# A change to a kernel

A Trainium2 kernel in Tile for eight cores. Each change is traced through the code before it is run; then its result is given, and at the end why.

## The inputs

From the reference program:

~~~python
kernel_name = 'mk_xattn_ffn_d1_seqx_r4_7722c1'
~~~

The reference program's inputs, by name, type and shape, before any split over the cores:

~~~text
x: bfloat16 [32, 128, 256]
ctx_512: bfloat16 [32, 128, 128]
L0_xattn_Wq: bfloat16 [256, 256]
L0_xattn_bq: bfloat16 [256]
L0_xattn_Wk: bfloat16 [128, 256]
L0_xattn_bk: bfloat16 [256]
L0_xattn_Wv: bfloat16 [128, 256]
L0_xattn_bv: bfloat16 [256]
L0_xattn_Wo: bfloat16 [256, 256]
L0_xattn_bo: bfloat16 [256]
L0_ffn_router_w: bfloat16 [256, 8]
L0_ffn_router_b: bfloat16 [8]
L0_ffn_routed_w1: bfloat16 [8, 256, 128]
L0_ffn_routed_w3: bfloat16 [8, 256, 128]
L0_ffn_routed_w2: bfloat16 [8, 128, 256]
L0_ffn_shared_w1: bfloat16 [2, 256, 128]
L0_ffn_shared_w3: bfloat16 [2, 256, 128]
L0_ffn_shared_w2: bfloat16 [2, 128, 256]
~~~

## The kernel

This version passes the check below.

~~~python
import concourse.bass as bass
import concourse.tile as tile
from concourse import mybir
from concourse.libnrt import PhysicalAddress, get_dma_mask_from_physical, logical_to_physical_core_id
from concourse.masks import make_identity
NCORE = 8
F32 = mybir.dt.float32
BF = mybir.dt.bfloat16
FP = mybir.dt.float16
U32 = mybir.dt.uint32
I32 = mybir.dt.int32
ACT = mybir.ActivationFunctionType
ALU = mybir.AluOpType
ET = mybir.EngineType
NH = 16
DK = 16
EPS = 1e-5
def input_shard_spec():
    rows = (("core_a", "core_b", "hbm"), None, None)
    return {"x": rows, "ctx_512": rows}
def kernel(tc: tile.TileContext, ins: dict, outs: list) -> None:
    nc = tc.nc
    out = outs[0]
    x_d, ctx_d = ins["x"], ins["ctx_512"]
    V, S, G, T, SP = nc.vector, nc.scalar, nc.gpsimd, nc.tensor, nc.sync
    with (
        tc.sbuf_pool(name="const", bufs=1) as cp,
        tc.sbuf_pool(name="work", bufs=1) as wk,
        tc.sbuf_pool(name="ring", bufs=4) as rg,
        tc.tile_pool(name="ps_s", bufs=4, space=bass.MemoryType.PSUM) as ps_s,
        tc.tile_pool(name="ps_w", bufs=2, space=bass.MemoryType.PSUM) as ps_w,
        tc.tile_pool(name="ps_a", bufs=1, space=bass.MemoryType.PSUM) as ps_a,
    ):
        xs = cp.tile([128, 4, 256], BF, name="xs")
        cs = cp.tile([128, 4, 128], BF, name="cs")
        wq = cp.tile([128, 2, 256], BF, name="wq")
        wkk = cp.tile([128, 256], BF, name="wkk")
        wv = cp.tile([128, 256], BF, name="wv")
        wo = cp.tile([128, 2, 256], BF, name="wo")
        rw = cp.tile([128, 2, 8], BF, name="rw")
        w1 = cp.tile([128, 10, 2, 128], BF, name="w1")
        w3 = cp.tile([128, 10, 2, 128], BF, name="w3")
        w2 = cp.tile([128, 10, 256], BF, name="w2")
        bz = cp.tile([128, 1032], BF, name="bz")
        lands = [cp.tile([128, NCORE, n, 256], BF, name="land%d" % n) for n in (3, 1)]
        res = cp.tile([128, 4, 256], BF, name="res")
        idb = cp.tile([128, 128], BF, name="idb")
        idf = cp.tile([128, 128], FP, name="idf")
        ones = cp.tile([128, 512], BF, name="ones")
        vaug = cp.tile([128, 4, NH, DK + 1], FP, name="vaug")
        mhalf = cp.tile([128, 4], F32, name="mhalf")
        iot = cp.tile([128, 8], F32, name="iot")
        par = cp.tile([128, 2], F32, name="par")
        pi = cp.tile([128, 1], I32, name="pi")
        pj = cp.tile([128, 1], I32, name="pj")
        gpad = cp.tile([128, 4, 128], FP, name="gpad")
        sel = cp.tile([128, 2, 128], FP, name="sel")
        actd = cp.tile([128, 2], F32, name="actd")
        ctT = wk.tile([128, 4, 128], BF, name="ctT")
        ke = [wk.tile([128, 2, 512], FP, name="ke%d" % p) for p in range(2)]
        qT = wk.tile([128, 4, 2, 128], FP, name="qT")
        rza = wk.tile([128, 4, NH], F32, name="rza")
        xn2T = wk.tile([128, 2, 512], FP, name="xn2T")
        gb = wk.tile([128, 8, 512], FP, name="gb")
        acc = ps_a.tile([128, 4, 256], F32, name="acc")
        xr = x_d.rearrange("b p d -> p b d")
        def wview(n):
            return ins[n].rearrange("e (p k) h -> p e k h", k=2)
        with tc.manual_schedule(engines={ET.PE, ET.Activation, ET.DVE, ET.Pool, ET.SP}):
            SP.dma_start(out=xs[:, 0:2, :], in_=xr[:, 0:2, :])
            S.dma_start(out=cs[:], in_=ctx_d.rearrange("b p d -> (b p) d").rearrange("(p j) d -> p j d", j=4))
            V.memset(ones[:], 1.0)
            make_identity(nc, idb[:])
            V.memset(bz[:].bitcast(F32), 0.0)
            S.dma_start(out=wkk[:], in_=ins["L0_xattn_Wk"][:, :])
            SP.dma_start(out=wq[:], in_=ins["L0_xattn_Wq"].rearrange("(p k) n -> p k n", k=2))
            def bias(eng, i, n, w=256):
                eng.dma_start(out=bz[0:1, i * 256:i * 256 + w], in_=ins[n][:].unsqueeze(0))
            bias(S, 1, "L0_xattn_bk")
            bias(S, 0, "L0_xattn_bq")
            SP.dma_start(out=wv[:], in_=ins["L0_xattn_Wv"][:, :])
            bias(SP, 2, "L0_xattn_bv")
            SP.dma_start(out=xs[:, 2:4, :], in_=xr[:, 2:4, :])
            SP.dma_start(out=wo[:], in_=ins["L0_xattn_Wo"].rearrange("(p k) n -> p k n", k=2))
            bias(SP, 3, "L0_xattn_bo")
            bias(SP, 4, "L0_ffn_router_b", 8)
            SP.dma_start(out=rw[:], in_=ins["L0_ffn_router_w"].rearrange("(p k) e -> p k e", k=2))
            SP.dma_start(out=w1[:, 8:10], in_=wview("L0_ffn_shared_w1"))
            SP.dma_start(out=w3[:, 8:10], in_=wview("L0_ffn_shared_w3"))
            SP.dma_start(out=w2[:, 8:10], in_=ins["L0_ffn_shared_w2"].rearrange("e p d -> p e d"))
            SP.dma_start(out=w1[:, 0:8], in_=wview("L0_ffn_routed_w1"))
            SP.dma_start(out=w3[:, 0:8], in_=wview("L0_ffn_routed_w3"))
            SP.dma_start(out=w2[:, 0:8], in_=ins["L0_ffn_routed_w2"].rearrange("e p d -> p e d"))
            wm = ps_w.tile([128, 512], F32, name="wm", tag="w")
            for _ in range(7):
                T.matmul(wm[:], lhsT=ones[:, 0:128], rhs=ones[:], start=True, stop=True)
            S.activation(actd[:], wm[:, 0:2], ACT.Exp, scale=0.0)
            V.memset(mhalf[:], -0.5)
            V.memset(vaug[:, :, :, DK:DK + 1], 1.0)
            V.memset(gpad[:].bitcast(F32), 0.0)
            G.iota(pi[:], pattern=[[1, 1]], base=0, channel_multiplier=1)
            V.tensor_scalar(pj[:], pi[:], 4, 1, op0=ALU.logical_shift_right, op1=ALU.bitwise_and)
            V.tensor_copy(par[:, 1:2], pj[:])
            V.tensor_scalar(par[:, 0:1], par[:, 1:2], -1.0, 1.0, op0=ALU.mult, op1=ALU.add)
            G.iota(iot[:], pattern=[[1, 8]], base=0, channel_multiplier=0, allow_small_or_imprecise_dtypes=True)
            V.tensor_copy(idf[:], idb[:])
            def rstd(mv, tag):
                rs = wk.tile([128, 1], F32, name="rs" + tag)
                ve = wk.tile([128, 1], F32, name="ve" + tag)
                V.tensor_scalar(ve[:], mv[:, 1:2], EPS, None, op0=ALU.add)
                G.tensor_tensor(rs[:], ve[:], mhalf[:, 0:1], op=ALU.pow)
                return rs
            def stats(src, tag):
                st = rg.tile([128, 6], F32, name="st")
                mv = wk.tile([128, 2], F32, name="mv" + tag)
                V.bn_stats(st[:], src)
                V.bn_aggr(mv[:], st[:])
                return mv, rstd(mv, tag)
            LN = {}
            def ls(b):
                LN[b] = stats(xs[:, b, :], "a%d" % b)
            def ln(b, eng):
                mv, rs = LN[b]
                xn = rg.tile([128, 256], FP, name="xn")
                eng.tensor_scalar(xn[:], xs[:, b, :], mv[:, 0:1], rs[:, 0:1], op0=ALU.subtract, op1=ALU.mult)
                LN[b] = xn
            def lt(b):
                px = ps_w.tile([128, 2, 128], FP, name="px", tag="w")
                for k in range(2):
                    T.transpose(px[:, k, :], LN[b][:, k::2], idf[:])
                xT = rg.tile([128, 2, 128], FP, name="xT")
                V.tensor_copy(xT[:], px[:])
                LN[b] = xT
            def lq(b):
                pq = ps_w.tile([128, 2, 128], F32, name="pq", tag="w")
                for m in range(2):
                    T.matmul(pq[:, m, :], lhsT=bz[:, m * 128:(m + 1) * 128], rhs=ones[:, 0:128], start=True, stop=False)
                    for k in range(2):
                        T.matmul(pq[:, m, :], lhsT=wq[:, k, m * 128:(m + 1) * 128], rhs=LN[b][:, k, :], start=False, stop=k == 1)
                V.tensor_copy(qT[:, b], pq[:])
            def ctxt():
                pt = ps_w.tile([128, 4, 128], BF, name="pt", tag="w")
                for j in range(4):
                    T.transpose(pt[:, j, :], cs[:, j, :], idb[:])
                V.tensor_copy(ctT[:].rearrange("d b (j q) -> d b j q", j=4), pt[:].rearrange("d j (b q) -> d b j q", b=4))
            def kproj(m):
                pk = ps_s.tile([128, 512], F32, name="pk", tag="s")
                T.matmul(pk[:], lhsT=wkk[:, m * 128:(m + 1) * 128], rhs=ctT[:].rearrange("p b t -> p (b t)"), start=True, stop=False)
                T.matmul(pk[:], lhsT=bz[:, 256 + m * 128:256 + (m + 1) * 128], rhs=ones[:], start=False, stop=True)
                V.tensor_scalar(ke[0][:, m, :], pk[:], par[:, 0:1], None, op0=ALU.mult)
                S.mul(ke[1][:, m, :], pk[:], par[:, 1:2])
            def vproj(h):
                pv = ps_s.tile([128, 2, 256], F32, name="pv", tag="s")
                for j in range(2):
                    T.matmul(pv[:, j, :], lhsT=ctT[:, 2 * h + j, :], rhs=wv[:], start=True, stop=False)
                    T.matmul(pv[:, j, :], lhsT=ones[:, 0:128], rhs=bz[:, 512:768], start=False, stop=True)
                V.tensor_copy(vaug[:, 2 * h:2 * h + 2, :, 0:DK], pv[:].rearrange("p b (h d) -> p b h d", d=DK))
            ETS = {}
            def sc(b):
                ETS[b] = []
                for g in range(4):
                    ps = ps_s.tile([128, 2, 2, 128], F32, name="psc", tag="s")
                    r = slice(32 * g, 32 * g + 32)
                    for m in range(2):
                        for p in range(2):
                            T.matmul(ps[:, m, p, :], lhsT=ke[p][r, m, b * 128:(b + 1) * 128], rhs=qT[r, b, m, :], start=True, stop=True, skip_group_check=True)
                    et = rg.tile([128, 2, 2, 128], BF, name="et", bufs=8)
                    S.activation(et[:], ps[:], ACT.Exp, scale=0.25)
                    ETS[b].append(et)
            ON = {}
            def av(b):
                po = ps_w.tile([128, NH, DK + 1], F32, name="po", tag="w")
                for g in range(4):
                    for m in range(2):
                        for p in range(2):
                            hd = m * 8 + 2 * g + p
                            T.matmul(po[:, hd, :], lhsT=ETS[b][g][:, m, p, :], rhs=vaug[:, b, hd, :], start=True, stop=True, skip_group_check=True)
                V.reciprocal(rza[:, b, :], po[:, :, DK])
                on = rg.tile([128, NH, DK], FP, name="on")
                V.tensor_tensor(on[:], po[:, :, 0:DK], rza[:, b, :].unsqueeze(2).to_broadcast([128, NH, DK]), op=ALU.mult)
                ON[b] = on
            def ot(b):
                onf = ON[b][:].rearrange("p h d -> p (h d)")
                pot = ps_w.tile([128, 2, 128], FP, name="pot", tag="w")
                for k in range(2):
                    T.transpose(pot[:, k, :], onf[:, k::2], idf[:])
                oT = rg.tile([128, 2, 128], FP, name="oT")
                V.tensor_copy(oT[:], pot[:])
                ON[b] = oT
            def resid(h):
                T.matmul(acc[:, 2 * h:2 * h + 2], lhsT=idb[:], rhs=xs[:, 2 * h:2 * h + 2, :], start=True, stop=False, skip_group_check=True)
                for j in range(2):
                    T.matmul(acc[:, 2 * h + j], lhsT=ones[:, 0:128], rhs=bz[:, 768:1024], start=False, stop=False, skip_group_check=True)
            def wout(b):
                for k in range(2):
                    T.matmul(acc[:, b, :], lhsT=ON[b][:, k, :], rhs=wo[:, k, :], start=False, stop=k == 1, skip_group_check=True)
                LN[b] = stats(acc[:, b, :], "b%d" % b)
            def na(b):
                mv, rs = LN[b]
                xn2 = rg.tile([128, 256], FP, name="xn2")
                V.tensor_scalar(xn2[:], acc[:, b, :], mv[:, 0:1], rs[:, 0:1], op0=ALU.subtract, op1=ALU.mult)
                LN[b] = xn2
            def nt(b):
                px2 = ps_w.tile([128, 2, 128], FP, name="px2", tag="w")
                for k in range(2):
                    T.transpose(px2[:, k, :], LN[b][:, k::2], idf[:])
                V.tensor_copy(xn2T[:, :, b * 128:(b + 1) * 128], px2[:])
            def router1(lo, n):
                hs = slice(lo, lo + n)
                pl = ps_w.tile([128, n, 8], F32, name="pl", tag="w")
                for j in range(n):
                    T.matmul(pl[:, j, :], lhsT=ones[:, 0:128], rhs=bz[:, 1024:1032], start=True, stop=False, skip_group_check=True)
                    for k in range(2):
                        T.matmul(pl[:, j, :], lhsT=xn2T[:, k, (lo + j) * 128:(lo + j + 1) * 128], rhs=rw[:, k, :], start=False, stop=k == 1, skip_group_check=True)
                lg = rg.tile([128, n, 8], F32, name="lg")
                V.tensor_copy(lg[:], pl[:])
                mx = rg.tile([128, n, 8], F32, name="mx")
                ix = rg.tile([128, n, 8], U32, name="ix")
                for j in range(n):
                    V.max(out=mx[:, j, :], in_=lg[:, j, :])
                d = rg.tile([128, n, 1], F32, name="d")
                V.tensor_tensor(d[:], mx[:, :, 0:1], mx[:, :, 1:2], op=ALU.subtract)
                th = rg.tile([128, n, 1], F32, name="th")
                S.activation(th[:], d[:], ACT.Tanh, scale=0.5)
                for j in range(n):
                    V.max_index(ix[:, j, :], mx[:, j, :], lg[:, j, :])
                ixf = rg.tile([128, n, 2], F32, name="ixf")
                V.tensor_copy(ixf[:], ix[:, :, 0:2])
                oh = rg.tile([128, n, 2, 8], F32, name="oh")
                V.tensor_tensor(oh[:], iot[:].unsqueeze(1).unsqueeze(1).to_broadcast([128, n, 2, 8]), ixf[:].unsqueeze(3).to_broadcast([128, n, 2, 8]), op=ALU.is_equal)
                gt = rg.tile([128, n, 2], F32, name="gt")
                V.tensor_scalar(gt[:, :, 0:1], th[:], 0.5, 0.5, op0=ALU.mult, op1=ALU.add)
                V.tensor_scalar(gt[:, :, 1:2], th[:], -0.5, 0.5, op0=ALU.mult, op1=ALU.add)
                V.tensor_tensor(oh[:], oh[:], gt[:].unsqueeze(3).to_broadcast([128, n, 2, 8]), op=ALU.mult)
                gv = gpad[:, hs, :].rearrange("p n (lo c) -> p n c lo", lo=4)[:, :, 0:2, :]
                V.tensor_tensor(gv, oh[:, :, 0, :].rearrange("p n (hi lo) -> p n hi lo", lo=4), oh[:, :, 1, :].rearrange("p n (hi lo) -> p n hi lo", lo=4), op=ALU.add)
            GT = {}
            def router2(lo, n):
                pgt = ps_w.tile([128, n, 128], FP, name="pgt", tag="w")
                for j in range(n):
                    T.transpose(pgt[:, j, :], gpad[:, lo + j, :], idf[:])
                gT = rg.tile([128, n, 128], FP, name="gT")
                V.tensor_copy(gT[:], pgt[:])
                GT[lo] = gT
            def gbc(lo, n, e):
                r = slice(32 * (e % 4), 32 * (e % 4) + 32)
                pg = ps_w.tile([128, n * 128], F32, name="pg", tag="w")
                T.matmul(pg[:], lhsT=sel[r, e // 4, :], rhs=GT[lo][r].rearrange("p n t -> p (n t)"), start=True, stop=True, skip_group_check=True)
                S.copy(gb[:, e, lo * 128:(lo + n) * 128], pg[:])
            ls(0)
            ctxt()
            ln(0, V)
            lt(0)
            kproj(0)
            kproj(1)
            lq(0)
            sc(0)
            ls(1)
            ln(1, V)
            vproj(0)
            lt(1)
            lq(1)
            sc(1)
            ls(2)
            ln(2, G)
            resid(0)
            av(0)
            lt(2)
            ot(0)
            lq(2)
            vproj(1)
            wout(0)
            sc(2)
            ls(3)
            ln(3, G)
            na(0)
            av(1)
            nt(0)
            lt(3)
            ot(1)
            lq(3)
            wout(1)
            resid(1)
            sc(3)
            na(1)
            av(2)
            nt(1)
            ot(2)
            V.memset(sel[:].bitcast(F32), 0.0)
            selv = sel[:].rearrange("p hi t -> p (hi t)")
            idv = idf[:].rearrange("p (lo c) -> p lo c", lo=4)
            for hi in range(2):
                V.tensor_reduce(par[:, hi:hi + 1], idv[:, :, hi], axis=mybir.AxisListType.X, op=ALU.add)
                V.tensor_scalar(sel[:, hi, :], sel[:, hi, :], par[:, hi:hi + 1], None, op0=ALU.add)
            wout(2)
            na(2)
            nt(2)
            router1(0, 3)
            PP = {}
            def up(key, lo, n, es):
                w = n * 128
                p1 = ps_s.tile([128, len(es), w], F32, name="p1", tag="s")
                p3 = ps_s.tile([128, len(es), w], F32, name="p3", tag="s")
                for p, wt in ((p1, w1), (p3, w3)):
                    for i, e in enumerate(es):
                        for k in range(2):
                            T.matmul(p[:, i, :], lhsT=wt[:, e, k, :], rhs=xn2T[:, k, lo * 128:lo * 128 + w], start=k == 0, stop=k == 1, skip_group_check=True)
                PP[key] = (p1, p3)
            def mid(key, lo, n, es):
                w = n * 128
                p1, p3 = PP[key]
                s = rg.tile([128, len(es), w], BF, name="s")
                S.activation(s[:], p1[:], ACT.Silu)
                if es[0] < 8:
                    sg = rg.tile([128, len(es), w], BF, name="sg")
                    V.tensor_tensor(sg[:], s[:], gb[:, es[0]:es[0] + len(es), lo * 128:lo * 128 + w], op=ALU.mult)
                    s = sg
                m = rg.tile([128, len(es), w], BF, name="m")
                V.tensor_tensor(m[:], s[:], p3[:], op=ALU.mult)
                PP[key] = m
            def down(key, lo, n, es, last):
                for i, e in enumerate(es):
                    for j in range(n):
                        T.matmul(acc[:, lo + j, :], lhsT=PP[key][:, i, j * 128:(j + 1) * 128], rhs=w2[:, e, :], start=False, stop=last and i == len(es) - 1, skip_group_check=True)
            av(3)
            order = [8, 9, 0, 1, 2, 3, 4, 5, 6, 7]
            up(8, 0, 3, [8])
            mid(8, 0, 3, [8])
            ot(3)
            up(9, 0, 3, [9])
            wout(3)
            mid(9, 0, 3, [9])
            router2(0, 3)
            gbc(0, 3, 0)
            gbc(0, 3, 1)
            down(8, 0, 3, [8], False)
            na(3)
            up(0, 0, 3, [0])
            mid(0, 0, 3, [0])
            nt(3)
            down(9, 0, 3, [9], False)
            for e in range(1, 8):
                if e == 1:
                    router1(3, 1)
                if e + 1 < 8:
                    gbc(0, 3, e + 1)
                up(e, 0, 3, [e])
                mid(e, 0, 3, [e])
                down(e - 1, 0, 3, [e - 1], False)
            for e0 in (0, 4):
                pg = ps_w.tile([128, 4, 128], F32, name="pgb", tag="w")
                for lo in range(4):
                    c = 32 * lo + e0 // 4
                    T.matmul(pg[:, lo, :], lhsT=gpad[:, 3, c:c + 1].to_broadcast([128, 128]), rhs=idf[:], start=True, stop=True, skip_group_check=True)
                S.copy(gb[:, e0:e0 + 4, 384:512], pg[:])
            up(18, 3, 1, [8, 9])
            mid(18, 3, 1, [8, 9])
            down(7, 0, 3, [7], True)
            S.copy(res[:, 0, :], acc[:, 0, :])
            V.tensor_copy(res[:, 1, :], acc[:, 1, :])
            S.copy(res[:, 2, :], acc[:, 2, :])
        outr = out.rearrange("(r b) p d -> p b r d", b=4)
        def send(cc, i, lo, n):
            recv = cc.sems[i]
            for arm in tc.SwitchCoreId([ET.Pool, ET.SP], n=256):
                rank = arm.logical % NCORE
                root = arm.logical - rank
                me = arm.pa.phys
                if rank == 0:
                    total = 0
                    for r in range(1, NCORE):
                        src = logical_to_physical_core_id(root + r, arm.node_id_4, trn_type="TRN2")
                        total += bin(get_dma_mask_from_physical(src, me)).count("1")
                    if i == 0:
                        cc.wait_entry_barrier(synchronizes=[lands[0][:], lands[1][:]])
                    SP.dma_start(outr[:, lo:lo + n, 0, :], res[:, lo:lo + n, :])
                    cc.wait_inc(recv, total, acquire=[lands[i][:]])
                    for j in range(lo, lo + n):
                        SP.dma_start(outr[:, j, 1:, :], lands[i][:, 1:, j - lo, :])
                else:
                    dst = logical_to_physical_core_id(root, arm.node_id_4, trn_type="TRN2")
                    pa = PhysicalAddress.from_phys(dst, node_id=arm.node_id_4)
                    cc.remote_dma(
                        lands[i][:, rank], res[:, lo:lo + n, :], remote_sem=recv,
                        pid=pa.pnc, routing_id=pa.rid, dma_engine_mask=get_dma_mask_from_physical(me, dst),
                    )
        with tc.collective(replica_groups=[list(range(NCORE))], shared_outs=[lands[0][:], lands[1][:]], sems=2) as cc:
            send(cc, 0, 0, 3)
            with tc.manual_schedule(engines={ET.PE, ET.Activation, ET.DVE}):
                prev = (18, [8, 9])
                for e in range(0, 8, 2):
                    up(20 + e, 3, 1, [e, e + 1])
                    mid(20 + e, 3, 1, [e, e + 1])
                    down(prev[0], 3, 1, prev[1], False)
                    prev = (20 + e, [e, e + 1])
                down(prev[0], 3, 1, prev[1], True)
                S.copy(res[:, 3, 0:128], acc[:, 3, 0:128])
                V.tensor_copy(res[:, 3, 128:256], acc[:, 3, 128:256])
            send(cc, 1, 3, 1)
~~~

## The check

Each version is built for the chip and then run in the instruction-level simulator with its race detector on. The run must end, and the outputs must be finite and agree with the reference within bounds. A version can fail by a data race, a semaphore race, a deadlock, NaN or inf, wrong values, a read of memory that it has not written, or a refusal by the build. The simulator fills memory that was never written with NaN and refuses most reads of bytes that still belong to an earlier tile. Tile gives a tile its slot at its first write; tiles of one tag take their slots in the order in which the code first writes them, while other ready work may be reordered; a deadlock over slots is found when the kernel is built.

## Change 1, to the kernel above

~~~diff
--- before.py
+++ after.py
@@ -28,7 +28,8 @@
         tc.sbuf_pool(name="work", bufs=1) as wk,
         tc.sbuf_pool(name="ring", bufs=4) as rg,
         tc.tile_pool(name="ps_s", bufs=4, space=bass.MemoryType.PSUM) as ps_s,
-        tc.tile_pool(name="ps_w", bufs=2, space=bass.MemoryType.PSUM) as ps_w,
+        tc.tile_pool(name="ps_o", bufs=1, space=bass.MemoryType.PSUM) as ps_o,
+        tc.tile_pool(name="ps_w", bufs=1, space=bass.MemoryType.PSUM) as ps_w,
         tc.tile_pool(name="ps_a", bufs=1, space=bass.MemoryType.PSUM) as ps_a,
     ):
         xs = cp.tile([128, 4, 256], BF, name="xs")
@@ -42,7 +43,7 @@
         w3 = cp.tile([128, 10, 2, 128], BF, name="w3")
         w2 = cp.tile([128, 10, 256], BF, name="w2")
         bz = cp.tile([128, 1032], BF, name="bz")
-        lands = [cp.tile([128, NCORE, n, 256], BF, name="land%d" % n) for n in (3, 1)]
+        lands = [cp.tile([128, NCORE, n, 256], BF, name="land%d" % i) for i, n in enumerate((2, 1, 1))]
         res = cp.tile([128, 4, 256], BF, name="res")
         idb = cp.tile([128, 128], BF, name="idb")
         idf = cp.tile([128, 128], FP, name="idf")
@@ -54,7 +55,6 @@
         pi = cp.tile([128, 1], I32, name="pi")
         pj = cp.tile([128, 1], I32, name="pj")
         gpad = cp.tile([128, 4, 128], FP, name="gpad")
-        sel = cp.tile([128, 2, 128], FP, name="sel")
         actd = cp.tile([128, 2], F32, name="actd")
         ctT = wk.tile([128, 4, 128], BF, name="ctT")
         ke = [wk.tile([128, 2, 512], FP, name="ke%d" % p) for p in range(2)]
@@ -72,15 +72,15 @@
             V.memset(ones[:], 1.0)
             make_identity(nc, idb[:])
             V.memset(bz[:].bitcast(F32), 0.0)
+            SP.dma_start(out=xs[:, 2:4, :], in_=xr[:, 2:4, :])
             S.dma_start(out=wkk[:], in_=ins["L0_xattn_Wk"][:, :])
-            SP.dma_start(out=wq[:], in_=ins["L0_xattn_Wq"].rearrange("(p k) n -> p k n", k=2))
             def bias(eng, i, n, w=256):
                 eng.dma_start(out=bz[0:1, i * 256:i * 256 + w], in_=ins[n][:].unsqueeze(0))
+            SP.dma_start(out=wq[:], in_=ins["L0_xattn_Wq"].rearrange("(p k) n -> p k n", k=2))
             bias(S, 1, "L0_xattn_bk")
             bias(S, 0, "L0_xattn_bq")
             SP.dma_start(out=wv[:], in_=ins["L0_xattn_Wv"][:, :])
             bias(SP, 2, "L0_xattn_bv")
-            SP.dma_start(out=xs[:, 2:4, :], in_=xr[:, 2:4, :])
             SP.dma_start(out=wo[:], in_=ins["L0_xattn_Wo"].rearrange("(p k) n -> p k n", k=2))
             bias(SP, 3, "L0_xattn_bo")
             bias(SP, 4, "L0_ffn_router_b", 8)
@@ -91,55 +91,64 @@
             SP.dma_start(out=w1[:, 0:8], in_=wview("L0_ffn_routed_w1"))
             SP.dma_start(out=w3[:, 0:8], in_=wview("L0_ffn_routed_w3"))
             SP.dma_start(out=w2[:, 0:8], in_=ins["L0_ffn_routed_w2"].rearrange("e p d -> p e d"))
+            S.activation(actd[:], ones[:, 0:2], ACT.Exp, scale=0.0)
             wm = ps_w.tile([128, 512], F32, name="wm", tag="w")
             for _ in range(7):
                 T.matmul(wm[:], lhsT=ones[:, 0:128], rhs=ones[:], start=True, stop=True)
-            S.activation(actd[:], wm[:, 0:2], ACT.Exp, scale=0.0)
             V.memset(mhalf[:], -0.5)
             V.memset(vaug[:, :, :, DK:DK + 1], 1.0)
             V.memset(gpad[:].bitcast(F32), 0.0)
             G.iota(pi[:], pattern=[[1, 1]], base=0, channel_multiplier=1)
             V.tensor_scalar(pj[:], pi[:], 4, 1, op0=ALU.logical_shift_right, op1=ALU.bitwise_and)
+            G.iota(iot[:], pattern=[[1, 8]], base=0, channel_multiplier=0, allow_small_or_imprecise_dtypes=True)
+            V.tensor_copy(idf[:], idb[:])
             V.tensor_copy(par[:, 1:2], pj[:])
             V.tensor_scalar(par[:, 0:1], par[:, 1:2], -1.0, 1.0, op0=ALU.mult, op1=ALU.add)
-            G.iota(iot[:], pattern=[[1, 8]], base=0, channel_multiplier=0, allow_small_or_imprecise_dtypes=True)
-            V.tensor_copy(idf[:], idb[:])
-            def rstd(mv, tag):
-                rs = wk.tile([128, 1], F32, name="rs" + tag)
-                ve = wk.tile([128, 1], F32, name="ve" + tag)
-                V.tensor_scalar(ve[:], mv[:, 1:2], EPS, None, op0=ALU.add)
-                G.tensor_tensor(rs[:], ve[:], mhalf[:, 0:1], op=ALU.pow)
-                return rs
-            def stats(src, tag):
-                st = rg.tile([128, 6], F32, name="st")
-                mv = wk.tile([128, 2], F32, name="mv" + tag)
-                V.bn_stats(st[:], src)
-                V.bn_aggr(mv[:], st[:])
-                return mv, rstd(mv, tag)
+            def stats(srcs, tag):
+                n = len(srcs)
+                mv = wk.tile([128, n, 2], F32, name="mv" + tag)
+                sts = []
+                for src in srcs:
+                    st = rg.tile([128, 6], F32, name="st")
+                    V.bn_stats(st[:], src)
+                    sts.append(st)
+                for i in range(n):
+                    V.bn_aggr(mv[:, i, :], sts[i][:])
+                rs = wk.tile([128, n], F32, name="rs" + tag)
+                ve = wk.tile([128, n], F32, name="ve" + tag)
+                V.tensor_scalar(ve[:], mv[:, :, 1], EPS, None, op0=ALU.add)
+                G.tensor_tensor(rs[:], ve[:], mhalf[:, 0:n], op=ALU.pow)
+                return mv, rs
             LN = {}
-            def ls(b):
-                LN[b] = stats(xs[:, b, :], "a%d" % b)
-            def ln(b, eng):
-                mv, rs = LN[b]
-                xn = rg.tile([128, 256], FP, name="xn")
-                eng.tensor_scalar(xn[:], xs[:, b, :], mv[:, 0:1], rs[:, 0:1], op0=ALU.subtract, op1=ALU.mult)
-                LN[b] = xn
-            def lt(b):
-                px = ps_w.tile([128, 2, 128], FP, name="px", tag="w")
+            XN = {}
+            def ls(h):
+                LN[h] = stats([xs[:, 2 * h + j, :] for j in range(2)], "a%d" % h)
+                XN[h] = rg.tile([128, 2, 256], FP, name="xn")
+            def ln(h, j, eng):
+                mv, rs = LN[h]
+                eng.tensor_scalar(XN[h][:, j, :], xs[:, 2 * h + j, :], mv[:, j, 0:1], rs[:, j:j + 1], op0=ALU.subtract, op1=ALU.mult)
+            def lt(h):
+                px = ps_w.tile([128, 2, 2, 128], FP, name="px", tag="w")
                 for k in range(2):
-                    T.transpose(px[:, k, :], LN[b][:, k::2], idf[:])
-                xT = rg.tile([128, 2, 128], FP, name="xT")
-                V.tensor_copy(xT[:], px[:])
-                LN[b] = xT
-            def lq(b):
-                pq = ps_w.tile([128, 2, 128], F32, name="pq", tag="w")
+                    for j in range(2):
+                        T.transpose(px[:, k, j, :], XN[h][:, j, k::2], idf[:])
+                xT = rg.tile([128, 2, 256], FP, name="xT")
+                V.tensor_copy(xT[:], px[:].rearrange("p k j t -> p k (j t)"))
+                LN[h] = xT
+            def lq(h):
+                pq = ps_o.tile([128, 2, 256], F32, name="pq", tag="o")
                 for m in range(2):
-                    T.matmul(pq[:, m, :], lhsT=bz[:, m * 128:(m + 1) * 128], rhs=ones[:, 0:128], start=True, stop=False)
+                    T.matmul(pq[:, m, :], lhsT=bz[:, m * 128:(m + 1) * 128], rhs=ones[:, 0:256], start=True, stop=False)
                     for k in range(2):
-                        T.matmul(pq[:, m, :], lhsT=wq[:, k, m * 128:(m + 1) * 128], rhs=LN[b][:, k, :], start=False, stop=k == 1)
-                V.tensor_copy(qT[:, b], pq[:])
+                        T.matmul(pq[:, m, :], lhsT=wq[:, k, m * 128:(m + 1) * 128], rhs=LN[h][:, k, :], start=False, stop=k == 1)
+                for m in range(2):
+                    dst, src = qT[:, 2 * h:2 * h + 2, m, :], pq[:, m, :].rearrange("p (j t) -> p j t", j=2)
+                    if h == 0 and m == 1:
+                        S.copy(dst, src)
+                    else:
+                        V.tensor_copy(dst, src)
             def ctxt():
-                pt = ps_w.tile([128, 4, 128], BF, name="pt", tag="w")
+                pt = ps_s.tile([128, 4, 128], BF, name="pt", tag="s")
                 for j in range(4):
                     T.transpose(pt[:, j, :], cs[:, j, :], idb[:])
                 V.tensor_copy(ctT[:].rearrange("d b (j q) -> d b j q", j=4), pt[:].rearrange("d j (b q) -> d b j q", b=4))
@@ -147,45 +156,57 @@
                 pk = ps_s.tile([128, 512], F32, name="pk", tag="s")
                 T.matmul(pk[:], lhsT=wkk[:, m * 128:(m + 1) * 128], rhs=ctT[:].rearrange("p b t -> p (b t)"), start=True, stop=False)
                 T.matmul(pk[:], lhsT=bz[:, 256 + m * 128:256 + (m + 1) * 128], rhs=ones[:], start=False, stop=True)
-                V.tensor_scalar(ke[0][:, m, :], pk[:], par[:, 0:1], None, op0=ALU.mult)
+                if m == 0:
+                    V.tensor_scalar(ke[0][:, m, :], pk[:], par[:, 0:1], None, op0=ALU.mult)
+                else:
+                    S.mul(ke[0][:, m, :], pk[:], par[:, 0:1])
                 S.mul(ke[1][:, m, :], pk[:], par[:, 1:2])
-            def vproj(h):
-                pv = ps_s.tile([128, 2, 256], F32, name="pv", tag="s")
+            def vproj(h, pool, tag, eng):
+                pv = pool.tile([128, 2, 256], F32, name="pv", tag=tag)
                 for j in range(2):
                     T.matmul(pv[:, j, :], lhsT=ctT[:, 2 * h + j, :], rhs=wv[:], start=True, stop=False)
                     T.matmul(pv[:, j, :], lhsT=ones[:, 0:128], rhs=bz[:, 512:768], start=False, stop=True)
-                V.tensor_copy(vaug[:, 2 * h:2 * h + 2, :, 0:DK], pv[:].rearrange("p b (h d) -> p b h d", d=DK))
+                eng.tensor_copy(vaug[:, 2 * h:2 * h + 2, :, 0:DK], pv[:].rearrange("p b (h d) -> p b h d", d=DK))
             ETS = {}
-            def sc(b):
-                ETS[b] = []
-                for g in range(4):
-                    ps = ps_s.tile([128, 2, 2, 128], F32, name="psc", tag="s")
-                    r = slice(32 * g, 32 * g + 32)
-                    for m in range(2):
-                        for p in range(2):
-                            T.matmul(ps[:, m, p, :], lhsT=ke[p][r, m, b * 128:(b + 1) * 128], rhs=qT[r, b, m, :], start=True, stop=True, skip_group_check=True)
+            def sc(b, g0):
+                pss = [ps_s.tile([128, 2, 2, 128], F32, name="psc", tag="s") for _ in range(2)]
+                for m in range(2):
+                    for p in range(2):
+                        for i in range(2):
+                            r = slice(32 * (g0 + i), 32 * (g0 + i) + 32)
+                            T.matmul(pss[i][:, m, p, :], lhsT=ke[p][r, m, b * 128:(b + 1) * 128], rhs=qT[r, b, m, :], start=True, stop=True, skip_group_check=True)
+                for i in range(2):
                     et = rg.tile([128, 2, 2, 128], BF, name="et", bufs=8)
-                    S.activation(et[:], ps[:], ACT.Exp, scale=0.25)
-                    ETS[b].append(et)
+                    S.activation(et[:], pss[i][:], ACT.Exp, scale=0.25)
+                    ETS[b, g0 + i] = et
+            PO = {}
             ON = {}
-            def av(b):
-                po = ps_w.tile([128, NH, DK + 1], F32, name="po", tag="w")
-                for g in range(4):
+            def av(b, g0):
+                if g0 == 0:
+                    PO[b] = ps_o.tile([128, NH, DK + 1], F32, name="po", tag="o")
+                for g in (g0, g0 + 1):
                     for m in range(2):
                         for p in range(2):
                             hd = m * 8 + 2 * g + p
-                            T.matmul(po[:, hd, :], lhsT=ETS[b][g][:, m, p, :], rhs=vaug[:, b, hd, :], start=True, stop=True, skip_group_check=True)
+                            T.matmul(PO[b][:, hd, :], lhsT=ETS[b, g][:, m, p, :], rhs=vaug[:, b, hd, :], start=True, stop=True, skip_group_check=True)
+            def onorm(b):
+                po = PO[b]
                 V.reciprocal(rza[:, b, :], po[:, :, DK])
                 on = rg.tile([128, NH, DK], FP, name="on")
                 V.tensor_tensor(on[:], po[:, :, 0:DK], rza[:, b, :].unsqueeze(2).to_broadcast([128, NH, DK]), op=ALU.mult)
                 ON[b] = on
-            def ot(b):
+            def cpy(eng, dst, src):
+                if eng is S:
+                    S.copy(dst, src)
+                else:
+                    eng.tensor_copy(dst, src)
+            def ot(b, eng=V):
                 onf = ON[b][:].rearrange("p h d -> p (h d)")
                 pot = ps_w.tile([128, 2, 128], FP, name="pot", tag="w")
                 for k in range(2):
                     T.transpose(pot[:, k, :], onf[:, k::2], idf[:])
                 oT = rg.tile([128, 2, 128], FP, name="oT")
-                V.tensor_copy(oT[:], pot[:])
+                cpy(eng, oT[:], pot[:])
                 ON[b] = oT
             def resid(h):
                 T.matmul(acc[:, 2 * h:2 * h + 2], lhsT=idb[:], rhs=xs[:, 2 * h:2 * h + 2, :], start=True, stop=False, skip_group_check=True)
@@ -194,19 +215,18 @@
             def wout(b):
                 for k in range(2):
                     T.matmul(acc[:, b, :], lhsT=ON[b][:, k, :], rhs=wo[:, k, :], start=False, stop=k == 1, skip_group_check=True)
-                LN[b] = stats(acc[:, b, :], "b%d" % b)
+                ON[b] = stats([acc[:, b, :]], "b%d" % b)
             def na(b):
-                mv, rs = LN[b]
+                mv, rs = ON[b]
                 xn2 = rg.tile([128, 256], FP, name="xn2")
-                V.tensor_scalar(xn2[:], acc[:, b, :], mv[:, 0:1], rs[:, 0:1], op0=ALU.subtract, op1=ALU.mult)
-                LN[b] = xn2
-            def nt(b):
+                V.tensor_scalar(xn2[:], acc[:, b, :], mv[:, 0, 0:1], rs[:, 0:1], op0=ALU.subtract, op1=ALU.mult)
+                ON[b] = xn2
+            def nt(b, eng=V):
                 px2 = ps_w.tile([128, 2, 128], FP, name="px2", tag="w")
                 for k in range(2):
-                    T.transpose(px2[:, k, :], LN[b][:, k::2], idf[:])
-                V.tensor_copy(xn2T[:, :, b * 128:(b + 1) * 128], px2[:])
-            def router1(lo, n):
-                hs = slice(lo, lo + n)
+                    T.transpose(px2[:, k, :], ON[b][:, k::2], idf[:])
+                cpy(eng, xn2T[:, :, b * 128:(b + 1) * 128], px2[:])
+            def router(lo, n):
                 pl = ps_w.tile([128, n, 8], F32, name="pl", tag="w")
                 for j in range(n):
                     T.matmul(pl[:, j, :], lhsT=ones[:, 0:128], rhs=bz[:, 1024:1032], start=True, stop=False, skip_group_check=True)
@@ -218,147 +238,146 @@
                 ix = rg.tile([128, n, 8], U32, name="ix")
                 for j in range(n):
                     V.max(out=mx[:, j, :], in_=lg[:, j, :])
+                for j in range(n):
+                    V.max_index(ix[:, j, :], mx[:, j, :], lg[:, j, :])
                 d = rg.tile([128, n, 1], F32, name="d")
-                V.tensor_tensor(d[:], mx[:, :, 0:1], mx[:, :, 1:2], op=ALU.subtract)
+                G.tensor_tensor(d[:], mx[:, :, 0:1], mx[:, :, 1:2], op=ALU.subtract)
                 th = rg.tile([128, n, 1], F32, name="th")
                 S.activation(th[:], d[:], ACT.Tanh, scale=0.5)
-                for j in range(n):
-                    V.max_index(ix[:, j, :], mx[:, j, :], lg[:, j, :])
                 ixf = rg.tile([128, n, 2], F32, name="ixf")
-                V.tensor_copy(ixf[:], ix[:, :, 0:2])
+                G.tensor_copy(ixf[:], ix[:, :, 0:2])
                 oh = rg.tile([128, n, 2, 8], F32, name="oh")
-                V.tensor_tensor(oh[:], iot[:].unsqueeze(1).unsqueeze(1).to_broadcast([128, n, 2, 8]), ixf[:].unsqueeze(3).to_broadcast([128, n, 2, 8]), op=ALU.is_equal)
+                G.tensor_tensor(oh[:], iot[:].unsqueeze(1).unsqueeze(1).to_broadcast([128, n, 2, 8]), ixf[:].unsqueeze(3).to_broadcast([128, n, 2, 8]), op=ALU.is_equal)
                 gt = rg.tile([128, n, 2], F32, name="gt")
-                V.tensor_scalar(gt[:, :, 0:1], th[:], 0.5, 0.5, op0=ALU.mult, op1=ALU.add)
-                V.tensor_scalar(gt[:, :, 1:2], th[:], -0.5, 0.5, op0=ALU.mult, op1=ALU.add)
-                V.tensor_tensor(oh[:], oh[:], gt[:].unsqueeze(3).to_broadcast([128, n, 2, 8]), op=ALU.mult)
-                gv = gpad[:, hs, :].rearrange("p n (lo c) -> p n c lo", lo=4)[:, :, 0:2, :]
-                V.tensor_tensor(gv, oh[:, :, 0, :].rearrange("p n (hi lo) -> p n hi lo", lo=4), oh[:, :, 1, :].rearrange("p n (hi lo) -> p n hi lo", lo=4), op=ALU.add)
-            GT = {}
-            def router2(lo, n):
-                pgt = ps_w.tile([128, n, 128], FP, name="pgt", tag="w")
-                for j in range(n):
-                    T.transpose(pgt[:, j, :], gpad[:, lo + j, :], idf[:])
-                gT = rg.tile([128, n, 128], FP, name="gT")
-                V.tensor_copy(gT[:], pgt[:])
-                GT[lo] = gT
-            def gbc(lo, n, e):
-                r = slice(32 * (e % 4), 32 * (e % 4) + 32)
-                pg = ps_w.tile([128, n * 128], F32, name="pg", tag="w")
-                T.matmul(pg[:], lhsT=sel[r, e // 4, :], rhs=GT[lo][r].rearrange("p n t -> p (n t)"), start=True, stop=True, skip_group_check=True)
-                S.copy(gb[:, e, lo * 128:(lo + n) * 128], pg[:])
-            ls(0)
-            ctxt()
-            ln(0, V)
-            lt(0)
-            kproj(0)
-            kproj(1)
-            lq(0)
-            sc(0)
-            ls(1)
-            ln(1, V)
-            vproj(0)
-            lt(1)
-            lq(1)
-            sc(1)
-            ls(2)
-            ln(2, G)
-            resid(0)
-            av(0)
-            lt(2)
-            ot(0)
-            lq(2)
-            vproj(1)
-            wout(0)
-            sc(2)
-            ls(3)
-            ln(3, G)
-            na(0)
-            av(1)
-            nt(0)
-            lt(3)
-            ot(1)
-            lq(3)
-            wout(1)
-            resid(1)
-            sc(3)
-            na(1)
-            av(2)
-            nt(1)
-            ot(2)
-            V.memset(sel[:].bitcast(F32), 0.0)
-            selv = sel[:].rearrange("p hi t -> p (hi t)")
-            idv = idf[:].rearrange("p (lo c) -> p lo c", lo=4)
-            for hi in range(2):
-                V.tensor_reduce(par[:, hi:hi + 1], idv[:, :, hi], axis=mybir.AxisListType.X, op=ALU.add)
-                V.tensor_scalar(sel[:, hi, :], sel[:, hi, :], par[:, hi:hi + 1], None, op0=ALU.add)
-            wout(2)
-            na(2)
-            nt(2)
-            router1(0, 3)
+                G.tensor_scalar(gt[:, :, 0:1], th[:], 0.5, 0.5, op0=ALU.mult, op1=ALU.add)
+                G.tensor_scalar(gt[:, :, 1:2], th[:], -0.5, 0.5, op0=ALU.mult, op1=ALU.add)
+                G.tensor_tensor(oh[:], oh[:], gt[:].unsqueeze(3).to_broadcast([128, n, 2, 8]), op=ALU.mult)
+                gv = gpad[:, lo:lo + n, :].rearrange("p n (lo c) -> p n c lo", lo=4)[:, :, 0:2, :]
+                G.tensor_tensor(gv, oh[:, :, 0, :].rearrange("p n (hi lo) -> p n hi lo", lo=4), oh[:, :, 1, :].rearrange("p n (hi lo) -> p n hi lo", lo=4), op=ALU.add)
+            def gbc(b0, n, es):
+                pg = ps_o.tile([128, len(es), n * 128], F32, name="pg", tag="o")
+                for i, e in enumerate(es):
+                    c = 32 * (e % 4) + e // 4
+                    for j in range(n):
+                        T.matmul(pg[:, i, j * 128:(j + 1) * 128], lhsT=gpad[:, b0 + j, c:c + 1].to_broadcast([128, 128]), rhs=idf[:], start=True, stop=True, skip_group_check=True)
+                S.copy(gb[:, es[0]:es[0] + len(es), b0 * 128:(b0 + n) * 128], pg[:])
             PP = {}
-            def up(key, lo, n, es):
+            def up(u):
+                lo, n, es = u
                 w = n * 128
-                p1 = ps_s.tile([128, len(es), w], F32, name="p1", tag="s")
-                p3 = ps_s.tile([128, len(es), w], F32, name="p3", tag="s")
-                for p, wt in ((p1, w1), (p3, w3)):
+                pp = ps_s.tile([128, 2, len(es), w], F32, name="pp", tag="s")
+                for a, wt in ((0, w1), (1, w3)):
                     for i, e in enumerate(es):
                         for k in range(2):
-                            T.matmul(p[:, i, :], lhsT=wt[:, e, k, :], rhs=xn2T[:, k, lo * 128:lo * 128 + w], start=k == 0, stop=k == 1, skip_group_check=True)
-                PP[key] = (p1, p3)
-            def mid(key, lo, n, es):
+                            T.matmul(pp[:, a, i, :], lhsT=wt[:, e, k, :], rhs=xn2T[:, k, lo * 128:lo * 128 + w], start=k == 0, stop=k == 1, skip_group_check=True)
+                s = rg.tile([128, len(es), w], BF, name="s")
+                S.activation(s[:], pp[:, 0], ACT.Silu)
+                PP[u] = (pp, s)
+            def mid(u):
+                lo, n, es = u
                 w = n * 128
-                p1, p3 = PP[key]
-                s = rg.tile([128, len(es), w], BF, name="s")
-                S.activation(s[:], p1[:], ACT.Silu)
+                pp, s = PP[u]
                 if es[0] < 8:
                     sg = rg.tile([128, len(es), w], BF, name="sg")
                     V.tensor_tensor(sg[:], s[:], gb[:, es[0]:es[0] + len(es), lo * 128:lo * 128 + w], op=ALU.mult)
                     s = sg
                 m = rg.tile([128, len(es), w], BF, name="m")
-                V.tensor_tensor(m[:], s[:], p3[:], op=ALU.mult)
-                PP[key] = m
-            def down(key, lo, n, es, last):
+                V.tensor_tensor(m[:], s[:], pp[:, 1], op=ALU.mult)
+                PP[u] = m
+            def down(u):
+                lo, n, es = u
                 for i, e in enumerate(es):
                     for j in range(n):
-                        T.matmul(acc[:, lo + j, :], lhsT=PP[key][:, i, j * 128:(j + 1) * 128], rhs=w2[:, e, :], start=False, stop=last and i == len(es) - 1, skip_group_check=True)
-            av(3)
-            order = [8, 9, 0, 1, 2, 3, 4, 5, 6, 7]
-            up(8, 0, 3, [8])
-            mid(8, 0, 3, [8])
-            ot(3)
-            up(9, 0, 3, [9])
+                        T.matmul(acc[:, lo + j, :], lhsT=PP[u][:, i, j * 128:(j + 1) * 128], rhs=w2[:, e, :], start=False, stop=e == 7, skip_group_check=True)
+            ls(0)
+            ctxt()
+            ln(0, 0, V)
+            ln(0, 1, V)
+            lt(0)
+            kproj(0)
+            kproj(1)
+            lq(0)
+            ls(1)
+            sc(0, 0)
+            sc(0, 2)
+            ln(1, 0, V)
+            ln(1, 1, G)
+            vproj(0, ps_w, "w", V)
+            sc(1, 0)
+            lt(1)
+            av(0, 0)
+            sc(1, 2)
+            av(0, 2)
+            onorm(0)
+            ot(0)
+            resid(0)
+            lq(1)
+            wout(0)
+            vproj(1, ps_w, "w", V)
+            sc(2, 0)
+            av(1, 0)
+            na(0)
+            sc(2, 2)
+            av(1, 2)
+            onorm(1)
+            nt(0)
+            ot(1)
+            wout(1)
+            sc(3, 0)
+            av(2, 0)
+            na(1)
+            sc(3, 2)
+            av(2, 2)
+            onorm(2)
+            nt(1)
+            ot(2)
+            resid(1)
+            wout(2)
+            router(0, 2)
+            av(3, 0)
+            UA = [(0, 2, (e,)) for e in (8, 9, 0, 1, 2, 3, 4, 5, 6, 7)]
+            UB = [(2, 1, (e, e + 1)) for e in (8, 0, 2, 4, 6)]
+            UC = [(3, 1, (e, e + 1)) for e in (8, 0, 2, 4, 6)]
+            up(UA[0])
+            na(2)
+            av(3, 2)
+            onorm(3)
+            nt(2)
+            up(UA[1])
+            mid(UA[0])
+            ot(3, S)
+            gbc(0, 2, (0, 1))
+            up(UA[2])
+            mid(UA[1])
             wout(3)
-            mid(9, 0, 3, [9])
-            router2(0, 3)
-            gbc(0, 3, 0)
-            gbc(0, 3, 1)
-            down(8, 0, 3, [8], False)
+            down(UA[0])
+            up(UA[3])
             na(3)
-            up(0, 0, 3, [0])
-            mid(0, 0, 3, [0])
-            nt(3)
-            down(9, 0, 3, [9], False)
-            for e in range(1, 8):
-                if e == 1:
-                    router1(3, 1)
-                if e + 1 < 8:
-                    gbc(0, 3, e + 1)
-                up(e, 0, 3, [e])
-                mid(e, 0, 3, [e])
-                down(e - 1, 0, 3, [e - 1], False)
-            for e0 in (0, 4):
-                pg = ps_w.tile([128, 4, 128], F32, name="pgb", tag="w")
-                for lo in range(4):
-                    c = 32 * lo + e0 // 4
-                    T.matmul(pg[:, lo, :], lhsT=gpad[:, 3, c:c + 1].to_broadcast([128, 128]), rhs=idf[:], start=True, stop=True, skip_group_check=True)
-                S.copy(gb[:, e0:e0 + 4, 384:512], pg[:])
-            up(18, 3, 1, [8, 9])
-            mid(18, 3, 1, [8, 9])
-            down(7, 0, 3, [7], True)
+            mid(UA[2])
+            gbc(0, 2, (2, 3))
+            nt(3, S)
+            down(UA[1])
+            up(UA[4])
+            mid(UA[3])
+            router(2, 2)
+            down(UA[2])
+            for i in range(5, 10):
+                if i == 5:
+                    gbc(0, 2, (4, 5))
+                if i == 7:
+                    gbc(0, 2, (6, 7))
+                up(UA[i])
+                mid(UA[i - 1])
+                down(UA[i - 2])
+            up(UB[0])
+            mid(UA[9])
+            down(UA[8])
+            gbc(2, 1, (0, 1, 2, 3))
+            up(UB[1])
+            mid(UB[0])
+            down(UA[9])
             S.copy(res[:, 0, :], acc[:, 0, :])
             V.tensor_copy(res[:, 1, :], acc[:, 1, :])
-            S.copy(res[:, 2, :], acc[:, 2, :])
         outr = out.rearrange("(r b) p d -> p b r d", b=4)
         def send(cc, i, lo, n):
             recv = cc.sems[i]
@@ -372,7 +391,7 @@
                         src = logical_to_physical_core_id(root + r, arm.node_id_4, trn_type="TRN2")
                         total += bin(get_dma_mask_from_physical(src, me)).count("1")
                     if i == 0:
-                        cc.wait_entry_barrier(synchronizes=[lands[0][:], lands[1][:]])
+                        cc.wait_entry_barrier(synchronizes=[t[:] for t in lands])
                     SP.dma_start(outr[:, lo:lo + n, 0, :], res[:, lo:lo + n, :])
                     cc.wait_inc(recv, total, acquire=[lands[i][:]])
                     for j in range(lo, lo + n):
@@ -384,16 +403,37 @@
                         lands[i][:, rank], res[:, lo:lo + n, :], remote_sem=recv,
                         pid=pa.pnc, routing_id=pa.rid, dma_engine_mask=get_dma_mask_from_physical(me, dst),
                     )
-        with tc.collective(replica_groups=[list(range(NCORE))], shared_outs=[lands[0][:], lands[1][:]], sems=2) as cc:
-            send(cc, 0, 0, 3)
+        with tc.collective(replica_groups=[list(range(NCORE))], shared_outs=[t[:] for t in lands], sems=3) as cc:
+            send(cc, 0, 0, 2)
             with tc.manual_schedule(engines={ET.PE, ET.Activation, ET.DVE}):
-                prev = (18, [8, 9])
-                for e in range(0, 8, 2):
-                    up(20 + e, 3, 1, [e, e + 1])
-                    mid(20 + e, 3, 1, [e, e + 1])
-                    down(prev[0], 3, 1, prev[1], False)
-                    prev = (20 + e, [e, e + 1])
-                down(prev[0], 3, 1, prev[1], True)
+                gbc(2, 1, (4, 5, 6, 7))
+                up(UB[2])
+                mid(UB[1])
+                down(UB[0])
+                up(UB[3])
+                mid(UB[2])
+                down(UB[1])
+                gbc(3, 1, (0, 1, 2, 3))
+                up(UB[4])
+                mid(UB[3])
+                down(UB[2])
+                up(UC[0])
+                mid(UB[4])
+                down(UB[3])
+                gbc(3, 1, (4, 5, 6, 7))
+                up(UC[1])
+                mid(UC[0])
+                down(UB[4])
+                V.tensor_copy(res[:, 2, :], acc[:, 2, :])
+            send(cc, 1, 2, 1)
+            with tc.manual_schedule(engines={ET.PE, ET.Activation, ET.DVE}):
+                for i in (2, 3, 4):
+                    up(UC[i])
+                    mid(UC[i - 1])
+                    down(UC[i - 2])
+                mid(UC[4])
+                down(UC[3])
+                down(UC[4])
                 S.copy(res[:, 3, 0:128], acc[:, 3, 0:128])
                 V.tensor_copy(res[:, 3, 128:256], acc[:, 3, 128:256])
-            send(cc, 1, 3, 1)
+            send(cc, 2, 3, 1)
~~~

### Trace

1. Diff in order.
 - Pools: new `ps_o` (1 slot), `ps_w` 2→1, `ps_s` 4, `ps_a` 1.
 - `lands` becomes sizes 2, 1, 1; `sel` goes.
 - `xs[:, 2:4]` loads earlier; the `actd` activation reads `ones`, not `wm`.
 - `stats`, `ls`, `ln`, `lt`, `lq` work on pairs of blocks; `pq` moves to `ps_o`, `pt` to `ps_s`.
 - `kproj(1)` is scaled on ScalarE; `vproj` uses `ps_w`; `sc` and `av` are split by `g0`; `po` goes to `ps_o`; `onorm` and `cpy` are new.
 - `router` moves work to GpSimd; `router2`, `GT` and `sel` vanish; `gbc` multiplies a broadcast `gpad` column by `idf`.
 - `up` uses one `pp` tile and issues Silu; units are UA, UB, UC.
 - Three sends, `sems=3`, and two manual schedules inside the collective.

2. PSUM space. `acc` is 4·256·4 = 4096 B per partition, two banks. `ps_s` 4 + `ps_o` 1 + `ps_w` 1 + 2 = 8 banks, which is all of them. Largest tiles: `pp` for UA is 2·1·256·4 = 2048 B; for UB 2·2·128·4 = 2048; `pg` is 2·256·4 or 4·128·4 = 2048; `pq` 2048; `po` 16·17·4 = 1088. Each fits one bank. `lands` total 8·(2+1+1)·512 B, unchanged.

3. Does the single `ps_o` slot deadlock? First writes in order: pq0, po0, pq1, po1, po2, po3, then `pg`s. po0's first matmul follows `lq(0)`, whose two copies are already queued. pq1 comes at `lq(1)`, after `onorm(0)`. po1 is at `av(1, 0)`, after the pq1 copies. `av(2, 0)` follows `onorm(1)`, `av(3, 0)` follows `onorm(2)`, and `gbc(0, 2, (0, 1))` follows `onorm(3)`. Every releasing reader precedes the next writer in program order, so no cycle arises here.

4. The `ps_w` slot: wm, px0, pv0, px1, pot0, pv1, px2(0), pot1, px2(1), pot2, pl, px2(2), pot3, px2(3), pl. `wm` now has no reader; its last accessor is TensorE, which also writes px0. pv0 is emptied by its V copy, queued before `lt(1)`'s transposes. pot3 and px2(3) are emptied by `cpy(S, ...)`, both before the next user. V's queue in front of these waits only on earlier work: `ln(1, 0)` needs the G pow from `ls(1)`, and `lt(1)` needs G's `ln(1, 1)`. Acyclic.

5. `ps_s` and rings. pt, pk0, pk1, then `sc(0, 0)` takes the fourth slot and pt's, already copied; `sc(0, 2)` takes pk0 and pk1, whose readers are queued. For `up`, UA[2]'s `pp` comes with UA[0]'s `mid` already issued; at most three are live. `et` has 8 slots: blocks 0 and 1 fill them, and `sc(2, 0)` reuses those read by `av(0, 0)`. `m` has at most three live: `down(UA[0])` precedes `mid(UA[2])`. No slot wait closes on itself.

6. Pair layer norm. `mv[:, i, :]` is filled by `bn_aggr`; `ve` takes `mv[:, :, 1]`, shape [128, n]; `mhalf[:, 0:n]` is written by the memset over 4 columns. `ln(1, 1, G)` writes `XN[1][:, 1]` from SBUF. `LN[h]` turns from tuple to `xT` only in `lt(h)`, after both `ln` calls. `px[:, k, j, :]` flattens to k, (j t), so `lq` column j·128+t lands in `qT[:, 2h+j, m, t]`. The same indices as before.

7. Shared-bank readers. In `lq(0)`, V reads `pq[:, 0]` and S reads `pq[:, 1]`, one bank. The Trainium skill (PSUM) says even read against read collides there. Both belong to one tile, and Tile serializes two engines on a bank of one tensor. In `up`/`mid`, S reads `pp[:, 0]` and V later reads `pp[:, 1]`; V's instruction consumes `s` directly or through `sg`, so it follows Silu's completion.

8. Interleaved row tiles in `sc`: for each (m, p), rows 32·g0 write `pss[0]`, rows 32·(g0+1) write `pss[1]`. The Trainium skill (PSUM) forbids different row tiles in one bank at once. The two are separate live tiles, hence separate banks, and each receives one row group. A bank changes row group only after its `Exp` has read it.

9. The router on GpSimd. Are any operands in PSUM? `lg` is copied out by V; `mx`, `ix`, `ixf`, `oh`, `gt`, `th`, `gpad` are all SBUF. Patterns have three free dims at most. S's Tanh waits on G's `d`, which waits on V.max; G's `gt` waits on `th`; all forward. Cores each touch their own partitions. Tile supplies the semaphores.

10. `gbc`: c = 32·(e%4) + e//4. `gv` maps e = 4·hi + lo to 32·lo + hi, so e=5 is 33 in both. Output row m, column t is Σp gpad[p, c]·idf[p, t] = gpad[t, c]. Blocks b0+j land at `gb` columns b0·128 onward. First uses: experts 0,1 precede `mid(UA[2])`; 2,3 precede `mid(UA[4])` at i=5; 4,5 at i=5 precede `mid(UA[6])` at i=7; 6,7 at i=7 precede `mid(UA[8])` at i=9. UB[1] has experts 0..3 ready, UB[3] has 4..7; UC[1] and UC[3] likewise.

11. Counting units. UA downs: 0, 1, 2 by hand, 3..7 in the loop for i=5..9, then 8, 9. UB downs 0..4 all precede the copy of `acc[:, 2, :]`. UC: loop i=2,3,4 gives down 0, 1, 2, then 3, 4. Each `mid` precedes its `down`. `down` writes acc 0 and 1 only after `na(0)` and `na(1)`.

12. `xn2T` for UA needs `nt(0)`, `nt(1)`: both precede `up(UA[0])`. UB and `router(2, 2)` need `nt(2)` and `nt(3, S)`: both issued. `ON[3]` goes oT, stats, xn2 in that order. Could a start clear another block's sum? `resid(0)` and `resid(1)` are the only starts in `acc`'s banks, each before that bank's `wout`s.

13. Reading `acc[:, 2]` beside block 3 of the same bank: `down(UC[0])` is issued after that copy, and Tile keeps V and TensorE apart within the bank. `par` has lost its later rewrite along with `sel`; nothing else names `sel` or `GT`.

14. Sends. i=0: lo 0, n 2, `lands[0]` [128, 8, 2, 256]; i=1: lo 2, `lands[1]`; i=2: lo 3, `lands[2]`. Shapes match `res[:, lo:lo + n, :]`, and `lands[i][:, 1:, j - lo, :]` stays in bounds. Three semaphores, one each, so no wait counts another send's increments. The entry barrier lists all three tiles. `res[:, 2]` is copied before send 1, `res[:, 3]` before send 2.

15. Weighing: no fault was met. The riskiest new access is the pool of single-slot PSUM users, most of all `lq(1)` reusing po0's bank; `onorm(0)`, queued before it, closes that. What remains is whether the builder accepts `is_equal` on GpSimd and a third send, on which no printed line raises an objection. The forecast is a pass.

Verdict before the run: it passes the check (chance of passing: 83 in 100).

### Result

The version was refused by the build.

~~~text
AssertionError: tensor_tensor on nc.gpsimd: is_equal with in0 dt.float32, in1 dt.float32 and out dt.float32 has no Pool-engine datapath: with a floating-point out the Pool engine runs only pow, or add, subtract and mult on floating-point inputs (neuron-cc: NCC_IBIR766 "the Pool engine only supports pow/add/subtract/mult for float TensorTensor", or NCC_IXCG966 / NCC_IXCG083 when in0 is a 32- or 64-bit integer); use nc.vector.tensor_tensor
~~~

## Trying a fix

The message refuses a tensor_tensor on nc.gpsimd with op is_equal, both inputs and the output float32. Pool has no datapath for it: with a floating-point output it runs only pow, add, subtract and mult. The line is the one-hot build in `router`: `iot` and `ixf` are F32, and so is `oh`. The change set this off by turning `V.tensor_tensor(oh[:], iot[:]...` into `G.tensor_tensor`. Step 9 checked memory spaces, not the operation; step 15 left it open. The repair must put the comparison on an engine that has it, and the message names nc.vector. The other Pool tensor_tensor calls use subtract, mult, add or pow on F32 inputs, so they can stay. `router` is the only place with `is_equal`, so one line serves both of its calls.

~~~diff
--- before.py
+++ after.py
@@ -248,5 +248,5 @@
                 G.tensor_copy(ixf[:], ix[:, :, 0:2])
                 oh = rg.tile([128, n, 2, 8], F32, name="oh")
-                G.tensor_tensor(oh[:], iot[:].unsqueeze(1).unsqueeze(1).to_broadcast([128, n, 2, 8]), ixf[:].unsqueeze(3).to_broadcast([128, n, 2, 8]), op=ALU.is_equal)
+                V.tensor_tensor(oh[:], iot[:].unsqueeze(1).unsqueeze(1).to_broadcast([128, n, 2, 8]), ixf[:].unsqueeze(3).to_broadcast([128, n, 2, 8]), op=ALU.is_equal)
                 gt = rg.tile([128, n, 2], F32, name="gt")
                 G.tensor_scalar(gt[:, :, 0:1], th[:], 0.5, 0.5, op0=ALU.mult, op1=ALU.add)
~~~

The comparison returns to VectorE in the form the passing kernel had. V now waits for Pool's `ixf` copy, which needs only V's earlier `max` and `max_index`; Pool then waits for V's `oh` before its multiply. Both waits point backwards in program order, so no cycle forms, and no tile or byte is added. The remaining risk is a fault hidden by the early refusal: Pool's U32 to F32 copy, the single-slot PSUM pools, or the third send. Chance of passing: 82 in 100.

The patched version passed the check.

The run confirms that one line was enough: the single-slot PSUM pools, the Pool copy to `ixf` and the third send also pass the check. The patched version was not run on a chip. The patch cures the fault, since the comparison now runs on an engine that has it. It gives up one moved operation, and VectorE's queue now waits for GpSimd's `ixf` copy. No second place needed mending.

## Why change 1 failed

A Pool `tensor_tensor` with a floating-point output has a fixed, short list of operations, and a comparison is not on it. The rule comes from the builder's message. It is decided by operation and dtype, before any schedule, slot or semaphore counts. Before the change, the choice of `V.tensor_tensor` for the one-hot comparison protected it.

On a chip. The build refuses this version, so no program exists and nothing reaches a chip.

The trace in hindsight. Step 9 went wrong. It asked "Are any operands in PSUM?", then looked at dims, waits and cores, and never paired each moved instruction's operation with the engine. Step 15 named `is_equal` on GpSimd and dismissed it because "no printed line raises an objection", which closes a question on the absence of a rule.

The printed code gave a warning, though not the rule: the one GpSimd `tensor_tensor` in the kernel before the change is `pow`, while `is_equal`, `subtract`, `mult` and `add` all ran as `V.tensor_tensor`. The exact list comes from the message.

A smaller gap: step 5 counted `pp`, `et` and `m` but never the ring tiles `s` and `sg` before it closed the slots. The patched version passed, so that gap hid no fault.

To carry over. When a change moves `tensor_tensor` calls from VectorE to GpSimd, check each one's operation together with its input and output dtypes: with a float output the Pool engine runs only `pow`, or `add`, `subtract` and `mult` on float inputs in a `tensor_tensor`, so a `tensor_tensor` with `is_equal` and a float output must stay on VectorE.
